# A change to a kernel

A Trainium2 kernel in raw Bass. Each change is traced through the code before it is run; then its result is given, and at the end why.

## The kernel

This version passes the check below. Parts that the changes do not touch are left out, as marked.

~~~python
from contextlib import ExitStack
import numpy as np
import concourse.bass as bass
from concourse import mybir
F32 = mybir.dt.float32
BF16 = mybir.dt.bfloat16
ALU = mybir.AluOpType
ACT = mybir.ActivationFunctionType
AX_X = mybir.AxisListType.X
P = 128
BATCH, T, C = 2, 2048, 256
H, HD = 16, 16
KC = C // P
CH = 512
NCH = T // CH
TILES = CH // P
OFFSETS = list(range(41)) + [128, 96, 384]
J = len(OFFSETS)
NEAR = 41
PAD = 384
GRP, HG = 4, H // 4
SLOT = 32
# ... lines 23 to 26 left out
BANK_J = 16
BANKS = [min(BANK_J, J - BANK_J * k) for k in range((J + BANK_J - 1) // BANK_J)]
# ... lines 29 to 31 left out
KROWS = 6 * HD
PRODUCTS = [(c, bank, r, g) for c in range(KC) for bank in range(len(BANKS)) for r in range(4)
            for g in range(BANKS[bank] // 4)]
# ... lines 35 to 41 stand in the diff
    SUMMED.append((ON_POOL[:_n].count(False), ON_POOL[:_n].count(True)))
END = len(PRODUCTS)
HEAD_ORDER = [2, 3, 0, 1]
HEAD_BANK = [0, 1, 6, 7]
QUADS = []
for _m, (_c, _bank, _r, _g) in enumerate(PRODUCTS):
    if _g == 0:
# ... lines 49 to 56 stand in the diff
           (END, "qk", 13), (END, "qk", 14), (END, "qk", 15), (END, "v", 0), (END, "v", 1), (END, "v", 2),
           (END, "v", 3)]
DVE_TAIL = [(17, "add", 0), (24, "center", 0), (29, "inverse", 0), (33, "normalise", 0), (43, "update", 0),
            (48, "center", 1), (54, "inverse", 1), (56, "normalise", 1), (74, "rope", 0), (80, "rope", 1),
            (87, "rope", 2), (END, "rope", 3)]
# ... lines 62 to 67 stand in the diff
    OC = INTER // P
    with ExitStack() as ctx:
        sb = lambda n, s, d: ctx.enter_context(nc.sbuf_tensor(n, s, d))
        sem = lambda n: ctx.enter_context(nc.semaphore(n))
        w1 = sb("w1", [P, 2, OC, C], F32)
        w2 = sb("w2", [P, 2, OC, C], F32)
        b1s = sb("b1s", [P, 2, OC], F32)
        b2s = sb("b2s", [1, 2, C], F32)
# ... lines 76 to 80 left out
        loaded = [sem("fold_loaded0"), sem("fold_loaded1")]
        mm_done, evac, stored = sem("fold_mm"), sem("fold_evac"), sem("fold_stored")
        start, weighted, acc_step = sem("fold_start"), sem("fold_weighted"), sem("fold_acc_step")
        block = ctx.enter_context(nc.Block())
        @block.sync
        def _(sp):
            with sp.Fori(0, NG // 2) as i:
                for s in range(2):
# ... lines 89 to 93 left out
                    sp.dma_start(b2s[:, s], b2[g].unsqueeze(0)).then_inc(loaded[s], 16)
        @block.tensor
        def _(pe):
            pe.wait_ge(start, 1)
            pe.sem_inc(mm_done, 2)
            with pe.Fori(0, NG // 2) as i:
                for s in range(2):
# ... lines 101 to 107 left out
                    pe.matmul(ps[0:1, s, 2, 0:C], column[:, :], acc[:, s, :], start=True, stop=True).then_inc(mm_done, 1)
# ... lines 109 to 131 left out
        def _(act):
# ... lines 133 to 139 left out
            act.dma_start(bc_d[0].unsqueeze(0), bc[:, 1]).then_inc(stored, 16)
            act.wait_ge(stored, 64 + 32 * NG + 32)
class LayerNorm:
    def __init__(self, sb, sem, PS, ones, spread, eps):
        self.PS, self.ones, self.spread, self.eps = PS, ones, spread, eps
# ... lines 145 to 149 left out
        (self.mean_ps, self.centered, self.squared, self.var_ps, self.sd_ready, self.rs_ready, self.rs_ps,
         self.xn_ready) = (sem(n) for n in ("mean_ps", "centered", "squared", "var_ps", "sd_ready", "rs_ready",
# ... lines 152 to 154 left out
    def mean(self, pe, banks, x):
        for k in range(KC):
            mm = pe.matmul(self.PS[:, banks[0], :], self.ones[:, :], x[:, k, :], start=(k == 0), stop=(k == KC - 1))
        mm.then_inc(self.mean_ps, 1)
# ... lines 159 to 164 left out
    def var(self, pe, n, banks):
        pe.wait_ge(self.squared, n)
        for k in range(KC):
            for q in range(TILES):
                mm = pe.matmul(self.PS[SLOT * q:SLOT * (q + 1), banks[1], 0:P], self.ones[:, 0:SLOT],
                               self.sq[:, k, q * P:(q + 1) * P], start=(k == 0), stop=(k == KC - 1))
        mm.then_inc(self.var_ps, 1)
    def root(self, act, n, banks):
        act.wait_ge(self.var_ps, n)
        act.activation(self.sd[:, :], self.PS[:, banks[1], 0:P], ACT.Sqrt, bias=self.eps[:, 0:1]).then_inc(self.sd_ready, 1)
# ... lines 175 to 177 left out
    def back(self, pe, n, banks):
        pe.wait_ge(self.rs_ready, n)
        for q in range(TILES):
            mm = pe.matmul(self.PS[:, banks[0], q * P:(q + 1) * P], self.spread[:, q, :], self.rs[:, :],
                           start=True, stop=True)
        mm.then_inc(self.rs_ps, 1)
    def normalise(self, dve, n, banks):
        dve.wait_ge(self.rs_ps, n)
        dve.tensor_tensor(self.xn[:, :, :], self.xm[:, :, :], self.wide(banks[0]), ALU.mult).then_inc(self.xn_ready, 1)
def local_stage(nc, I, D):
    with ExitStack() as ctx:
        sb = lambda n, s, d: ctx.enter_context(nc.sbuf_tensor(n, s, d))
        sem = lambda n: ctx.enter_context(nc.semaphore(n))
        PS = ctx.enter_context(nc.psum_tensor("PSa", [P, 8, CH], F32))
        TP = PS[:, 3, :].bitcast(BF16).rearrange("p (h t) -> p h t", h=8)
        ones = sb("ones", [P, P], F32)
        spread = sb("spread", [P, TILES, P], F32)
        eps = sb("eps", [P, 1], F32)
        ident = sb("ident", [P, P], F32)
# ... lines 197 to 212 stand in the diff
        cosc = sb("cosc", [P, CH], F32)
        sinc = sb("sinc", [P, CH], F32)
        mtc = sb("mtc", [P, KC, C], F32)
        bcc = sb("bcc", [P, KC], F32)
# ... lines 217 to 223 stand in the diff
        attn = sb("attn", [P, H, J], F32)
        rest = sb("rest", [P, H, NEAR], F32)
        parts = sb("parts", [P, H, PARTS, NEAR], BF16)
# ... lines 227 to 238 stand in the diff
        qparts = sb("qparts", [P, 2, PARTS, CH], BF16)
        vb = sb("vb", [P, TILES, H, SLOT], F32)
        first_ld = sem("first_ld")
# ... lines 242 to 248 stand in the diff
        prod_p_ready, prod_p_used = sem("prod_p_ready"), sem("prod_p_used")
        sc_sb, l_ps, lg_ready = sem("sc_sb"), sem("l_ps"), sem("lg_ready")
        lg_shifted, exp_ready, attn_ready = sem("lg_shifted"), sem("exp_ready"), sem("attn_ready")
        part_cast, rest_ready, parts_ready = sem("part_cast"), sem("rest_ready"), sem("parts_ready")
        tp_ps, tp_sb, sp_ps, a_sb = sem("tp_ps"), sem("tp_sb"), sem("sp_ps"), sem("a_sb")
        far_step, far_ready, pv_ps, o_sb = sem("far_step"), sem("far_ready"), sem("pv_ps"), sem("o_sb")
        y_ps, ffn_ps, x_updated, dve_step = sem("y_ps"), sem("ffn_ps"), sem("x_updated"), sem("dve_step")
        qkb_ps, qkb_read, rope_cast, rope_rest, qparts_ready = (
            sem("qkb_ps"), sem("qkb_read"), sem("rope_cast"), sem("rope_rest"), sem("qparts_ready"))
        qparts_stored = [sem("qparts_stored0"), sem("qparts_stored1")]
        vb_ps, vb_sb = sem("vb_ps"), sem("vb_sb")
        ln = LayerNorm(sb, sem, PS, ones, spread, eps)
        xn, xn_ready = ln.xn, ln.xn_ready
        HEAD_BANKS, TAIL_BANKS = (0, 1), (4, 5)
        head_ln = lambda h: h * 3 + 1
# ... lines 264 to 270 stand in the diff
                sp.dma_start(dst, src).then_inc(const_ld, 16)
            sp.dma_start(xh[:, :, :], I["xT"][:, CH:2 * CH].rearrange("(k p) t -> p k t", p=P)).then_inc(head_ld, 16)
            sp.dma_start(spread[:, :, :], I["spread"]).then_inc(first_ld, 16)
            sp.dma_start(wqkv[:, :, :], I["wqkv"].rearrange("(k p) n -> p k n", p=P)).then_inc(first_ld, 16)
            const(hmask[:, :], I["hmask"])
            const(ident[:, :], I["ident"])
            const(identb[:, :], I["identb"])
            const(band[:, :], I["band"])
# ... lines 279 to 295 stand in the diff
                sp.dma_start(xc[:, :, :], I["xT"][:, cols].rearrange("(k p) t -> p k t", p=P)).then_inc(tail_ld, 16)
                sp.dma_start(cosc[:, :], I["cosT"][:, cols]).then_inc(tail_ld, 16)
                sp.dma_start(sinc[:, :], I["sinT"][:, cols]).then_inc(tail_ld, 16)
# ... lines 299 to 301 left out
            def tail_stores(s):
                cols = bass.ds(s * CH, CH)
# ... lines 304 to 308 left out
            with sp.Fori(0, BATCH) as b:
                with sp.Fori(0, NCH) as n:
                    it = b * NCH + n
# ... lines 312 to 322 stand in the diff
                                 .rearrange("(k p) t -> p k t", p=P)).then_inc(head_ld, 16)
                    tail_stores(it)
            sp.wait_ge(v_sb, NG * 2 + 2)
            tail_loads(NG)
            tail_stores(NG)
            sp.wait_ge(pad_stored, 16 * BATCH)
            sp.wait_ge(x_stored, 16 * (NG + 1) + 16)
            for u in range(2):
                sp.wait_ge(qparts_stored[u], 32 * (NG + 1))
            sp.wait_ge(vb_stored, 16 * (NG + 1))
# ... lines 333 to 339 stand in the diff
            pool.memset(sj[:, :, :], 0.0).then_inc(filled, 1)
            pool.memset(vb[:, :, :, :], 0.0).then_inc(filled, 1)
            pool.wait_ge(filled, 4)
            pool.memset(vb[:, :, :, HD:HD + 1], 1.0).then_inc(filled, 1)
            pool.wait_ge(const_ld, 16 * N_CONST)
            pool.tensor_scalar(se_w[:, :], se_t[:, :], HD ** -0.5, HD ** -0.5, ALU.mult, ALU.add).then_inc(made, 1)
            pool.wait_ge(made, 1)
            for r in range(4):
                view = sj[:, :, :].rearrange("p (a r) (s h) -> p a r s h", r=4, s=4)[:, :, r, r, :]
# ... lines 349 to 386 stand in the diff
                                i.then_inc(far_step, 1)
                                pool.wait_ge(far_step, t * 5 + 2 * f + 1)
                        pool.sem_inc(far_ready, 1)
        @block.tensor
        def _(pe):
            pe.wait_ge(filled, 5)
            pe.wait_ge(first_ld, 32)
            def head_qk(h, p):
# ... lines 395 to 397 left out
                for k in range(KC):
                    mm = pe.matmul(PS[:, HEAD_BANK[p], :], wqkv[:, k, u * P:(u + 1) * P], xn[:, k, :],
                                   start=(k == 0), stop=(k == KC - 1))
                mm.then_inc(qk_ps, 1)
            def head_v(h, s):
                if s % 2 == 0:
                    pe.wait_ge(qk_sb, h * 4 + (1 + s // 2))
                for k in range(KC):
                    mm = pe.matmul(PS[:, s // 2, (s % 2) * C:(s % 2 + 1) * C], xn[:, k, s * P:(s + 1) * P],
                                   wqkv[:, k, 2 * C:3 * C], start=(k == 0), stop=(k == KC - 1))
                mm.then_inc(v_ps, 1)
            def tail(s, step, i):
# ... lines 410 to 419 stand in the diff
                    ln.mean(pe, TAIL_BANKS, xc)
                elif step == "var":
                    ln.var(pe, tail_ln(s, i), TAIL_BANKS)
                elif step == "back":
                    ln.back(pe, tail_ln(s, i), TAIL_BANKS)
                elif step == "ffn":
# ... lines 426 to 428 left out
                    mm = pe.matmul(PS[:, 2 + m, :], mtc[:, k, m * P:(m + 1) * P], xn[:, k, :],
                                   start=(k == 0), stop=(k == KC - 1))
                    if k == KC - 1:
                        mm.then_inc(ffn_ps, 1)
                elif step == "qk":
                    u, half, k = i // 4, i // 2 % 2, i % 2
# ... lines 435 to 438 left out
                    mm = pe.matmul(PS[:, (2, 4, 2, 0)[u] + half, :], (wqkv_b, wrot)[half][:, k, u * P:(u + 1) * P], xn[:, k, :],
                                   start=(k == 0), stop=(k == KC - 1))
                    if i % 4 == 3:
                        mm.then_inc(qkb_ps, 1)
                else:
                    if i == 2:
                        pe.wait_ge(vb_sb, s * 2 + 1)
                    for k in range(KC):
                        mm = pe.matmul(PS[:, 6, (i % 2) * C:(i % 2 + 1) * C], xn[:, k, i * P:(i + 1) * P],
                                       wqkv_b[:, k, 2 * C:3 * C], start=(k == 0), stop=(k == KC - 1))
                    mm.then_inc(vb_ps, 1)
            def scores_to_tokens(it, u, c):
                if c == 0 and u == 0:
                    pe.wait_ge(sc_sb, it * 6 + 6)
                    pe.wait_ge(qkb_read, it * 4 + 3)
                else:
                    pe.wait_ge(lg_ready, (it * TILES + u) * 2 + c)
# ... lines 456 to 460 left out
            def weights_to_offsets(t, half):
                if half == 0:
                    pe.wait_ge(parts_ready, t + 1)
                pe.wait_ge(tp_sb, t * 2 + half)
# ... lines 465 to 478 left out
            pe.wait_ge(const_ld, 16 * N_CONST)
            pe.wait_ge(made, 5)
            with pe.Fori(0, BATCH) as b:
                with pe.Fori(0, NCH) as n:
                    it = b * NCH + n
                    for quad in QUADS:
                        c, bank, r, _ = PRODUCTS[quad[0]]
                        unit = c * len(BANKS) + bank
                        if r == 0:
                            if unit >= 2:
                                pe.wait_ge(sc_sb, it * 6 + (unit - 1))
                            else:
                                pe.wait_ge(v_sb, it * 2 + (unit + 1))
                        on_dve = [RANK[m] for m in quad if not ON_POOL[m]]
                        on_pool = [RANK[m] for m in quad if ON_POOL[m]]
                        if on_dve:
                            pe.wait_ge(prod_d_ready, it * N_DVE + (on_dve[-1] + 1))
# ... lines 496 to 504 stand in the diff
                    for c in range(KC):
                        scores_to_tokens(it, 0, c)
                    for step, i in steps_at(PE_TAIL, END):
                        tail(it, step, i)
                    for u in range(TILES):
                        t = it * TILES + u
                        for half in range(2):
                            weights_to_offsets(t, half)
# ... lines 513 to 517 left out
                        for q in range(6):
# ... lines 519 to 523 left out
                            for tt in range(first, min(first + 32, P if q < 4 else NEAR - 1)):
                                a = (2 * P - 1 - tt) if q < 4 else (P - 1 - tt)
                                mm = pe.matmul(PS[:, 4 + q % 3, (tt - first) * H:(tt - first + 1) * H],
                                               band[:, a:a + P], parts_t[:, :, tt], start=True, stop=True)
                            mm.then_inc(sp_ps, 1)
# ... lines 529 to 532 left out
                        elif u == 1:
                            ln.var(pe, head_ln(it + 1), HEAD_BANKS)
                        elif u == TILES - 1:
# ... lines 536 to 538 left out
                        if u == TILES - 1:
                            head_qk(it + 1, 2)
                        if u == 0:
# ... lines 542 to 558 stand in the diff
                                head_v(it + 1, s)
                            pe.wait_ge(o_sb, t + 1)
                            head_qk(it + 1, 3)
            for m in range(END + 1):
                for step, i in steps_at(PE_TAIL, m):
                    tail(NG, step, i)
        @block.scalar
        def _(act):
            act.wait_ge(filled, 5)
            QKD = [D["q_d"], D["k_d"]]
            def head_out(h, col, p):
                act.wait_ge(qk_ps, h * 4 + (p + 1))
                u = HEAD_ORDER[p]
                dst = qT[:, u, :] if u < 2 else kT[:, u - 2, bass.ds(col, CH)]
# ... lines 573 to 585 stand in the diff
            def tail(s, step, i):
                if step == "square":
                    ln.square(act, tail_ln(s, i))
                elif step == "root":
                    ln.root(act, tail_ln(s, i), TAIL_BANKS)
                elif step == "cast":
                    for part in range(2):
                        cast_part(s, i, part)
                elif step == "store":
                    act.wait_ge(qparts_ready, s * 4 + i + 1)
                    dst = QKD[i // 2][:, (i % 2) * P:(i % 2 + 1) * P, bass.ds(s * CH, CH)]
                    act.dma_start(dst.rearrange("s p t -> p s t"), qparts[:, i % 2, :, :]).then_inc(qparts_stored[i % 2], 16)
            def values_out(s, i):
                act.wait_ge(vb_stored, s * 16)
                act.wait_ge(vb_ps, s * 4 + (2 * i + 2))
                act.copy(vb[:, 2 * i:2 * i + 2, :, 0:HD],
                         PS[:, 6, :].rearrange("p (s h d) -> p s h d", s=2, d=HD)).then_inc(vb_sb, 1)
# ... lines 603 to 608 left out
            def casts(t):
                act.wait_ge(attn_ready, t + 1)
                act.wait_ge(tp_ps, t * 2)
                act.copy(parts[:, :, 0, :], attn[:, :, 0:NEAR]).then_inc(part_cast, 1)
                act.wait_ge(rest_ready, t + 1)
                act.copy(parts[:, :, 1, :], rest[:, :, :]).then_inc(part_cast, 1)
            def band_out(t, q):
                act.wait_ge(sp_ps, t * 6 + (q + 1))
                nt = 32 if q < 5 else NEAR - 1 - 32
                dst = a0[:, :, 32 * q:32 * q + 32] if q < 4 else a1[:, :, 32 * (q - 4):32 * (q - 4) + nt]
                act.copy(dst, PS[:, 4 + q % 3, 0:nt * H].rearrange("p (t h) -> p h t", h=H)).then_inc(a_sb, 1)
# ... lines 620 to 623 left out
            act.wait_ge(pad_stored, 16 * BATCH)
            for s in range(2):
                head_v_out(0, s)
            with act.Fori(0, BATCH) as b:
                with act.Fori(0, NCH) as n:
# ... lines 629 to 641 left out
                    for u in range(TILES):
# ... lines 643 to 655 left out
                        elif u == TILES - 2:
                            ln.root(act, head_ln(it + 1), HEAD_BANKS)
                        elif u == TILES - 1:
                            for p in range(3):
                                head_out(it + 1, next_col, p)
# ... lines 661 to 667 stand in the diff
                    head_out(it + 1, next_col, 3)
            for m in range(END):
# ... lines 670 to 678 left out
        def _(dve):
            dve.wait_ge(filled, 5)
# ... lines 681 to 684 left out
            def tail(s, step, i):
                if step == "add":
                    dve.wait_ge(tail_ld, s * TAIL_LOADS + TAIL_LOADS)
                    dve.wait_ge(y_ps, s * 2 + 2)
                    dve.tensor_tensor(xc[:, :, :], xc[:, :, :], PS[:, 2:2 + KC, :], ALU.add).then_inc(x_updated, 1)
# ... lines 690 to 697 left out
                elif step == "update":
                    dve.wait_ge(ffn_ps, s * 2 + 2)
                    for m in range(KC):
                        last = dve.scalar_tensor_tensor(out=xc[:, m, :], in0=PS[:, 2 + m, :], scalar=bcc[:, m:m + 1],
# ... lines 702 to 706 left out
            def rotation(s, i):
# ... lines 708 to 711 left out
                dve.tensor_tensor(rope_b[:, :], PS[:, bank + 1, :], sinc[:, :], ALU.mult).then_inc(qkb_read, 1)
                dve.wait_ge(qkb_read, s * 4 + (i + 1))
                dve.tensor_tensor(rope_q[:, :], rope_a[:, :], rope_b[:, :], ALU.add).then_inc(rope_done, 1)
                dve.wait_ge(rope_done, s * 4 + (i + 1))
# ... lines 716 to 718 left out
                dve.wait_ge(rope_cast, s * 8 + (2 * i + 1))
                dve.tensor_tensor(rope_a[:, :], rope_q[:, :], qparts[:, i % 2, 0, :], ALU.subtract).then_inc(rope_rest, 1)
# ... lines 721 to 731 stand in the diff
                    i = dve.tensor_reduce(red[:, 0, 8 * c:8 * c + 8], lg[:, c].rearrange("p j h -> p h j"), AX_X, ALU.max)
                then(i)
                for c in range(KC):
                    i = dve.tensor_tensor(lg[:, c], lg[:, c],
                                          red[:, 0, 8 * c:8 * c + 8].unsqueeze(1).broadcast_to([P, J, 8]), ALU.subtract)
# ... lines 737 to 756 left out
            dve.wait_ge(const_ld, 16 * N_CONST)
            with dve.Fori(0, BATCH) as b:
                with dve.Fori(0, NCH) as n:
# ... lines 760 to 766 left out
                    for m, (c, bank, r, g) in enumerate(PRODUCTS):
                        if (bank, r, g) == (0, 0, 0):
                            dve.wait_ge(qk_sb, it * 4 + 3 + c)
                        if not ON_POOL[m]:
                            if k >= RING:
                                dve.wait_ge(prod_d_used, it * N_DVE + (k - RING + 1))
                            off = OFFSETS[BANK_J * bank + 4 * g + r]
                            dve.tensor_tensor(prod_d[:, k % RING, :], PS[:, HEAD_BANK[2 + c], :],
                                              kT[:, c, bass.ds(n * CH + (PAD - off), CH)], ALU.mult).then_inc(prod_d_ready, 1)
                            k += 1
# ... lines 777 to 783 stand in the diff
                        t = it * TILES + u
                        for half in range(2):
                            dve.wait_ge(tp_ps, t * 2 + (half + 1))
# ... lines 787 to 793 stand in the diff
                            ln.center(dve, head_ln(it + 1), HEAD_BANKS, xh)
                        elif u == TILES - 2:
                            ln.inverse(dve, head_ln(it + 1))
                        elif u == TILES - 1:
# ... lines 798 to 802 left out
def full_attention(nc, D):
# ... lines 804 to 824 left out
    with ExitStack() as ctx:
        sb = lambda n, s, d: ctx.enter_context(nc.sbuf_tensor(n, s, d))
        sem = lambda n: ctx.enter_context(nc.semaphore(n))
        ps_s = ctx.enter_context(nc.psum_tensor("ps_s", [P, 2, 2, CH], F32))
        ps_m = ctx.enter_context(nc.psum_tensor("ps_m", [P, 3, CH], F32))
        ps_o = ctx.enter_context(nc.psum_tensor("ps_o", [P, CH], F32))
# ... lines 831 to 845 left out
        k0_ld, q0_ld = sem("c_k0_ld"), sem("c_q0_ld")
        (const_ld, filled, qk_ld, qk_ready, va_ld, vb_ld, vc_ld, s_ps, p_ready, pv_done, m_ps, m_read, nm_step,
         nmp_ready, nmt_sb, neg_ld, o_ps, o_sb, orc_ready, on_ready, o_stored) = (sem("c_" + n) for n in (
# ... lines 849 to 882 left out
        def _(pool):
# ... lines 884 to 887 left out
            def load_qk(b, g, G):
                rows = bass.ds(g * (GRP * HD), GRP * HD)
# ... lines 890 to 936 left out
        def _(pe):
# ... lines 938 to 956 left out
            def sums(x, pos, part, n=None):
                if part == 0:
                    pe.wait_ge(o_sb, (x if n is None else n) + 1)
                    for q in range(TILES):
                        mm = pe.matmul(ps_m[SLOT * q:SLOT * (q + 1), pos % 3, 0:P], sel[:, :], ou[:, q * P:(q + 1) * P],
                                       start=True, stop=True)
                else:
                    pe.wait_ge(orc_ready, (x if n is None else n) + 1)
                    for q in range(TILES):
                        mm = pe.matmul(ps_m[:, pos % 3, q * P:(q + 1) * P], spread[:, q, :], orc[:, :],
# ... lines 967 to 972 left out
            def weigh(kt, ready):
                pe.wait_ge(p_ready, ready)
                for j in range(GRP):
                    mm = pe.matmul(ps_o[SLOT * j:SLOT * (j + 1), :], vg[:, kt, j, :], pr[:, kt % 2, j, :],
# ... lines 977 to 988 left out
            def iteration(x, steps, plan, q, slot, group, sets, groups):
                pos = 0
                pe.wait_ge(neg_ld, x * 16)
                for kk in range(KT):
# ... lines 993 to 997 left out
                    for pair in range(2):
                        pe.wait_ge(p_ready, x * (2 * KT) + (2 * kk + pair + 1 - 2 * KT))
                        for jj in range(2):
                            j = 2 * pair + jj
                            mm = pe.matmul(ps_s[:, pair, jj, :],
# ... lines 1003 to 1129 left out
def final_stage(nc, I, D, out):
    with ExitStack() as ctx:
        sb = lambda n, s, d: ctx.enter_context(nc.sbuf_tensor(n, s, d))
        sem = lambda n: ctx.enter_context(nc.semaphore("f_" + n))
        PS = ctx.enter_context(nc.psum_tensor("PSf", [P, 8, CH], F32))
# ... lines 1135 to 1137 left out
        wo = sb("f_wo", [P, HG, C], F32)
        xc = sb("f_xc", [P, 2, KC, CH], F32)
        oT = sb("f_oT", [P, 2, HG, CH], F32)
        mtc = sb("f_mtc", [P, 2, KC, C], F32)
        bcc = sb("f_bcc", [P, 2, KC], F32)
        filled, const_ld, y_ps, x_added, ffn_ps, x_updated = (
            sem(n) for n in ("filled", "const_ld", "y_ps", "x_added", "ffn_ps", "x_updated"))
# ... lines 1145 to 1175 left out
        def _(pe):
            pe.sem_inc(y_ps, 4)
            def project(i, s, m):
                if m == 0:
                    pe.wait_ge(o_ld[s], i * (16 * HG) + 16 * HG)
                for g in range(HG):
                    mm = pe.matmul(PS[:, 2 * s + m, :], wo[:, g, m * P:(m + 1) * P], oT[:, s, g, :],
                                   start=(g == 0), stop=(g == HG - 1))
                mm.then_inc(y_ps, 1)
            def pair(i, last):
                for s in range(2):
# ... lines 1187 to 1198 left out
                    for m in range(KC):
                        for k in range(KC):
                            mm = pe.matmul(PS[:, 6 + m, :], mtc[:, s, k, m * P:(m + 1) * P], ln.xn[:, k, :],
                                           start=(k == 0), stop=(k == KC - 1))
                        mm.then_inc(ffn_ps, 1)
            pe.wait_ge(filled, 2)
# ... lines 1205 to 1211 left out
        def _(act):
            act.dma_start(spread[:, :, :], I["spread"]).then_inc(const_ld, 16)
            act.wait_ge(filled, 2)
# ... lines 1215 to 1223 left out
        def _(dve):
            def add(i, s):
                dve.wait_ge(rest_ld[s], i * 48 + 48)
                dve.wait_ge(y_ps, i * 4 + (2 * s + 6))
                dve.tensor_tensor(xc[:, s], xc[:, s], PS[:, 2 * s:2 * s + KC, :], ALU.add).then_inc(x_added, 1)
            def pair(i, last):
                for s in range(2):
# ... lines 1231 to 1237 left out
                    for m in range(KC):
                        last_op = dve.scalar_tensor_tensor(out=xc[:, s, m, :], in0=PS[:, 6 + m, :], scalar=bcc[:, s, m:m + 1],
                                                           in1=xc[:, s, m, :], op0=ALU.add, op1=ALU.add)
                    last_op.then_inc(x_updated, 1)
            add(0, 0)
            with dve.Fori(0, PAIRS - 1) as i:
                pair(i, False)
            pair(PAIRS - 1, True)
def build(nc, I, out):
    dram = lambda n, s, d: nc.dram_tensor(n, s, d, kind="Internal").ap()
# ... lines 1248 to 1254 stand in the diff
        "k_d": dram("k_d", (PARTS, C, CH + BATCH * T), BF16),
        "o_d": dram("o_d", (2 + BATCH * HG * NCH, P, CH), F32),
        "identb": I["identb"],
        "one_rows": I["one_rows"],
        "sel": I["sel"],
        "spread": I["spread"],
# ... lines 1261 to 1265 left out
def constants():
# ... lines 1267 to 1275 left out
    vmask = np.where(t.T[:, :, None] >= np.array(OFFSETS)[None, None, :], f(0), np.finfo(f).min).astype(f)
# ... lines 1277 to 1280 left out
    return {
# ... lines 1282 to 1287 left out
        "spread": (p[:, None, None] == (SLOT * np.arange(TILES)[None, :, None] + 8 * (p[None, None, :] // SLOT))).astype(f),
    }
def kernel(**inputs):
    import concourse.bacc as bacc
    from concourse.bass_utils import run_bass_kernel_spmd
    a = {k[3:]: np.asarray(v) for k, v in inputs.items()}
    tokens = BATCH * T
# ... lines 1295 to 1303 stand in the diff
        **constants(),
    }
    arrays = {n: np.ascontiguousarray(v) for n, v in arrays.items()}
    nc = bacc.Bacc("TRN2", target_bir_lowering=False, num_devices=1)
    I = {n: nc.dram_tensor("in_" + n, v.shape, mybir.dt.from_np(v.dtype), kind="ExternalInput").ap()
         for n, v in arrays.items()}
    out = nc.dram_tensor("out_T", (C, tokens), F32, kind="ExternalOutput").ap()
# ... lines 1311 to 1313 left out
~~~

## The check

Each version is built for the chip and then run in the instruction-level simulator with its race detector on. The run must end, and the outputs must be finite and agree with the reference within bounds. A version can fail by a data race, a semaphore race, a deadlock, NaN or inf, wrong values, a read of memory that it has not written, or a refusal by the build. The simulator fills memory that was never written with NaN and refuses most reads of bytes that still belong to an earlier tile.

## Change 1, to the kernel above

~~~diff
--- before.py
+++ after.py
@@ -35,7 +35,7 @@
 POOL_SHARE = 42
 ON_POOL = [(k * POOL_SHARE) % len(PRODUCTS) < POOL_SHARE for k in range(len(PRODUCTS))]
 N_DVE, N_POOL = ON_POOL.count(False), ON_POOL.count(True)
-RING = 8
+RING, RING_P = 8, 7
 SUMMED = []
 for _unit in range(KC * len(BANKS)):
     _n = sum(1 for c, bank, _, _ in PRODUCTS if c * len(BANKS) + bank <= _unit)
@@ -49,8 +49,7 @@
         QUADS.append([])
     QUADS[-1].append(_m)
 RANK = [ON_POOL[:_m].count(ON_POOL[_m]) for _m in range(END)]
-PE_TAIL = [(0, "y", 0), (1, "y", 1), (2, "y", 2), (3, "y", 3), (4, "y", 4), (5, "y", 5), (6, "y", 6),
-           (7, "y", 7), (19, "mean", 0), (26, "var", 0), (28, "back", 0), (33, "ffn", 0), (35, "ffn", 1),
+PE_TAIL = [(0, "y", 0), (1, "y", 1), (2, "y", 2), (3, "y", 3), (19, "mean", 0), (26, "var", 0), (28, "back", 0), (33, "ffn", 0), (35, "ffn", 1),
            (37, "ffn", 2), (39, "ffn", 3), (44, "mean", 1), (50, "var", 1), (54, "back", 1), (57, "qk", 0),
            (59, "qk", 1), (61, "qk", 2), (63, "qk", 3), (66, "qk", 4), (68, "qk", 5), (70, "qk", 6),
            (72, "qk", 7), (75, "qk", 8), (77, "qk", 9), (79, "qk", 10), (81, "qk", 11), (END, "qk", 12),
@@ -62,6 +61,8 @@
 ACT_TAIL = [(16, "scores", 0), (26, "square", 0), (28, "root", 0), (32, "scores", 1), (44, "scores", 2),
             (51, "square", 1), (53, "root", 1), (60, "scores", 3), (75, "cast", 0), (76, "scores", 4),
             (81, "store", 0), (83, "cast", 1), (87, "scores", 5), (87, "store", 1), (87, "cast", 2)]
+def head_slots(v):
+    return v.rearrange("p (n s d) -> p n s d", s=4, d=HD)[:, :, 0:4:3, :]
 def steps_at(table, m):
     return [(step, i) for pos, step, i in table if pos == m]
 def fold_ffn(nc, W1, W2T, b1, b2, mt_d, bc_d):
@@ -197,16 +198,15 @@
         identb = sb("identb", [P, P], BF16)
         band = sb("band", [PARTS * NEAR, EBW], BF16)
         wqkv = sb("wqkv", [P, KC, 3 * C], F32)
-        wo = sb("wo", [P, HG, C], F32)
+        wo = sb("wo", [P, KC, C], F32)
         wqkv_b = sb("wqkv_b", [P, KC, 3 * C], F32)
         wrot = sb("wrot", [P, KC, 2 * C], F32)
         hmask = sb("hmask", [P, 8], F32)
         se_t = sb("se_t", [P, J], F32)
         se_w = sb("se_w", [P, J], F32)
         sj = sb("sj", [P, J, SLOT], F32)
-        pbias = sb("pbias", [P, KC, J, 8], F32)
+        pbias = sb("pbias", [P, KC, len(BANKS)], F32)
         vmask = sb("vmask", [P, T // P, J], F32)
-        bias = sb("bias", [P, KC, J, 8], F32)
         gain = sb("gain", [P, H], F32)
         xh = sb("xh", [P, KC, CH], F32)
         xc = sb("xc", [P, KC, CH], F32)
@@ -217,7 +217,7 @@
         qT = sb("qT", [P, KC, CH], F32)
         kT = sb("kT", [P, KC, PAD + T], F32)
         prod_d = sb("prod_d", [P, RING, CH], F32)
-        prod_p = sb("prod_p", [P, RING, CH], F32)
+        prod_p = sb("prod_p", [P, RING_P, CH], F32)
         sc = sb("sc", [P, 2 * len(BANKS), CH], F32)
         lg = sb("lg", [P, KC, J, 8], F32)
         red = sb("red", [P, 4, H], F32)
@@ -227,12 +227,12 @@
         parts_t = sb("parts_t", [PARTS * NEAR, H, P], BF16)
         a0 = sb("a0", [P, H, P], F32)
         a1 = sb("a1", [P, H, NEAR - 1], F32)
-        vnew = sb("vnew", [P, TILES, H, HD], F32)
-        v7 = sb("v7", [P, TILES + 3, H, HD], F32)
-        v96 = sb("v96", [P, TILES, H, HD], F32)
+        vnew = sb("vnew", [P, TILES, H * SLOT], F32)
+        v7 = sb("v7", [P, TILES + 3, H * SLOT], F32)
+        v96 = sb("v96", [P, TILES, H * SLOT], F32)
         far = sb("far", [P, 2, H, HD], F32)
         fart = sb("fart", [P, H, HD], F32)
-        oT = sb("oT", [P, HG, CH], F32)
+        oT = sb("oT", [P, KC, CH], F32)
         rope_a = sb("rope_a", [P, CH], F32)
         rope_b = sb("rope_b", [P, CH], F32)
         rope_q = sb("rope_q", [P, CH], F32)
@@ -242,7 +242,7 @@
         const_ld, filled, made = sem("const_ld"), sem("filled"), sem("made")
         pad_stored = sem("pad_stored")
         head_ld, tail_ld, v_stored, v_ld = sem("head_ld"), sem("tail_ld"), sem("v_stored"), sem("v_ld")
-        bias_ready, rope_done = sem("bias_ready"), sem("rope_done")
+        rope_done = sem("rope_done")
         x_stored, vb_stored = sem("x_stored"), sem("vb_stored")
         qk_ps, qk_sb, v_ps, v_sb = sem("qk_ps"), sem("qk_sb"), sem("v_ps"), sem("v_sb")
         prod_d_ready, prod_d_used = sem("prod_d_ready"), sem("prod_d_used")
@@ -264,7 +264,7 @@
         tail_ln = lambda s, l: s * 3 + (l + 2)
         block = ctx.enter_context(nc.Block())
         TAIL_LOADS = 16 * 5
-        N_CONST = 10 + 8 + 1
+        N_CONST = 10 + 8
         @block.sync
         def _(sp):
             def const(dst, src):
@@ -279,17 +279,16 @@
             const(wqkv_b[:, :, :], I["wqkv_b"].rearrange("(k p) n -> p k n", p=P))
             const(wrot[:, :, :], I["wrot"].rearrange("(k p) n -> p k n", p=P))
             const(vmask[:, :, :], I["vmask"])
-            const(wo[:, :, :], I["wo"].rearrange("g p n -> p g n"))
+            const(wo[:, :, :], I["wo"].rearrange("(k p) n -> p k n", p=P))
             const(gain[:, :], I["gain"].partition_broadcast(P))
-            for c in range(KC):
-                const(pbias[:, c], I["pos_bias"][:, 8 * c:8 * c + 8].partition_broadcast(P))
+            const(pbias[:, :, :], I["pos_bias"])
             sp.wait_ge(filled, 1)
             for h in range(8):
                 const(se_t[HD * h:HD * (h + 1), :], I["se_t"])
             sp.wait_ge(filled, 2)
             for b in range(BATCH):
                 sp.dma_start(D["v_d"][b, 0:PAD, :].rearrange("(k p) n -> p k n", p=P),
-                             vnew[:, 0:3].rearrange("p k h d -> p k (h d)")).then_inc(pad_stored, 16)
+                             vnew[:, 0:3, :]).then_inc(pad_stored, 16)
             def tail_loads(s):
                 cols = bass.ds(s * CH, CH)
                 sp.wait_ge(x_stored, s * 16 + 16)
@@ -312,11 +311,11 @@
                     sp.wait_ge(v_sb, it * 2 + 2)
                     tail_loads(it)
                     sp.dma_start(D["v_d"][b, bass.ds(n * CH + PAD, CH), :].rearrange("(k p) n -> p k n", p=P),
-                                 vnew[:, :, :, :].rearrange("p k h d -> p k (h d)")).then_inc(v_stored, 16)
+                                 vnew[:, :, :]).then_inc(v_stored, 16)
                     sp.wait_ge(v_stored, it * 16 + 16)
-                    sp.dma_start(v7[:, :, :, :].rearrange("p k h d -> p k (h d)"),
+                    sp.dma_start(v7[:, :, :],
                                  D["v_d"][b, bass.ds(n * CH, CH + PAD), :].rearrange("(k p) n -> p k n", p=P)).then_inc(v_ld, 16)
-                    sp.dma_start(v96[:, :, :, :].rearrange("p k h d -> p k (h d)"),
+                    sp.dma_start(v96[:, :, :],
                                  D["v_d"][b, bass.ds(n * CH + PAD - 96, CH), :].rearrange("(k p) n -> p k n", p=P)).then_inc(v_ld, 16)
                     sp.wait_ge(ln.centered, head_ln(it))
                     sp.dma_start(xh[:, :, :], I["xT"][:, bass.ds(it * CH + 2 * CH, CH)]
@@ -333,7 +332,7 @@
         @block.gpsimd
         def _(pool):
             pool.memset(ones[:, :], 1.0 / C).then_inc(filled, 1)
-            pool.memset(vnew[:, :, :, :], 0.0).then_inc(filled, 1)
+            pool.memset(vnew[:, :, :], 0.0).then_inc(filled, 1)
             pool.memset(kT[:, :, 0:PAD], 0.0)
             pool.memset(eps[:, :], EPS)
             pool.memset(oT[:, :, :], 0.0)
@@ -349,38 +348,32 @@
                 w = se_w[:, :].rearrange("p (a r) -> p a r", r=4)[:, :, r]
                 pool.tensor_tensor(view, w.unsqueeze(2).broadcast_to([P, J // 4, 8]),
                                    hmask[:, :].unsqueeze(1).broadcast_to([P, J // 4, 8]), ALU.mult).then_inc(made, 1)
-            def bias_of(t, tile):
-                pool.wait_ge(lg_ready, t * 2)
-                for c in range(KC):
-                    mask = vmask[:, bass.ds(tile, 1), :].rearrange("p a j -> p (a j)").unsqueeze(2).broadcast_to([P, J, 8])
-                    pool.tensor_tensor(bias[:, c], pbias[:, c], mask, ALU.add).then_inc(bias_ready, 1)
             with pool.Fori(0, BATCH) as b:
                 with pool.Fori(0, NCH) as n:
                     it = b * NCH + n
-                    bias_of(it * TILES, n * TILES)
                     k = 0
                     for m, (c, bank, r, g) in enumerate(PRODUCTS):
                         if (bank, r, g) == (0, 0, 0):
                             pool.wait_ge(qk_sb, it * 4 + 3 + c)
                         if ON_POOL[m]:
-                            if k >= RING:
-                                pool.wait_ge(prod_p_used, it * N_POOL + (k - RING + 1))
+                            if k >= RING_P:
+                                pool.wait_ge(prod_p_used, it * N_POOL + (k - RING_P + 1))
                             off = OFFSETS[BANK_J * bank + 4 * g + r]
-                            pool.tensor_tensor(prod_p[:, k % RING, :], qT[:, c, :],
+                            pool.tensor_tensor(prod_p[:, k % RING_P, :], qT[:, c, :],
                                                kT[:, c, bass.ds(n * CH + (PAD - off), CH)], ALU.mult).then_inc(prod_p_ready, 1)
                             k += 1
                     pool.wait_ge(v_ld, it * 32 + 32)
                     for u in range(TILES):
                         t = it * TILES + u
-                        if u < TILES - 1:
-                            bias_of(t + 1, n * TILES + (u + 1))
                         pool.wait_ge(attn_ready, t + 1)
                         if u >= 2:
                             pool.wait_ge(pv_ps, t - 1)
                         for f, src in enumerate((v7[:, u + 2], v96[:, u], v7[:, u])):
                             w = attn[:, :, NEAR + f:NEAR + f + 1].broadcast_to([P, H, HD])
+                            w = w.rearrange("p (n s) d -> p n s d", s=2)
                             dst = far[:, u % 2, :, :] if f == 0 else fart[:, :, :]
-                            pool.tensor_tensor(dst, w, src[:, :, :], ALU.mult).then_inc(far_step, 1)
+                            dst = dst.rearrange("p (n s) d -> p n s d", s=2)
+                            pool.tensor_tensor(dst, w, head_slots(src), ALU.mult).then_inc(far_step, 1)
                             if f:
                                 pool.wait_ge(far_step, t * 5 + 2 * f)
                                 i = pool.tensor_tensor(far[:, u % 2, :, :], far[:, u % 2, :, :], fart[:, :, :], ALU.add)
@@ -410,10 +403,10 @@
                 if step == "y":
                     if i == 0:
                         pe.wait_ge(o_sb, s * TILES)
-                    m, g = i // HG, i % HG
-                    mm = pe.matmul(PS[:, 2 + m, :], wo[:, g, m * P:(m + 1) * P], oT[:, g, :],
-                                   start=(g == 0), stop=(g == HG - 1))
-                    if g == HG - 1:
+                    m, k = i // KC, i % KC
+                    mm = pe.matmul(PS[:, 2 + m, :], wo[:, k, m * P:(m + 1) * P], oT[:, k, :],
+                                   start=(k == 0), stop=(k == KC - 1))
+                    if k == KC - 1:
                         mm.then_inc(y_ps, 1)
                 elif step == "mean":
                     pe.wait_ge(x_updated, s * 2 + (1 + i))
@@ -496,9 +489,9 @@
                         if on_pool:
                             pe.wait_ge(prod_p_ready, it * N_POOL + (on_pool[-1] + 1))
                         for g, m in enumerate(quad):
-                            rhs, used = (prod_p, prod_p_used) if ON_POOL[m] else (prod_d, prod_d_used)
+                            rhs, ring, used = (prod_p, RING_P, prod_p_used) if ON_POOL[m] else (prod_d, RING, prod_d_used)
                             pe.matmul(PS[SLOT * g:SLOT * (g + 1), unit % 2, :], sj[:, BANK_J * bank + 4 * g + r, :],
-                                      rhs[:, RANK[m] % RING, :], start=(r == 0), stop=(r == 3)).then_inc(used, 1)
+                                      rhs[:, RANK[m] % ring, :], start=(r == 0), stop=(r == 3)).then_inc(used, 1)
                         for m in quad:
                             for step, i in steps_at(PE_TAIL, m):
                                 tail(it, step, i)
@@ -542,17 +535,20 @@
                             pe.wait_ge(v_ld, it * 32 + 32)
                         pe.wait_ge(far_ready, t + 1)
                         pe.wait_ge(o_sb, t)
-                        for g in range(HG):
-                            for step in range(3):
-                                for jh in range(GRP):
-                                    h = GRP * g + jh
-                                    out = PS[SLOT * jh:SLOT * jh + HD, 7, g * P:(g + 1) * P]
-                                    if step == 0:
-                                        pe.matmul(out, v7[:, u + 3, h, :], a0[:, h, :], start=True, stop=False)
-                                    elif step == 1:
-                                        pe.matmul(out[:, 0:NEAR - 1], v7[:, u + 2, h, :], a1[:, h, :], start=False, stop=False)
-                                    else:
-                                        mm = pe.matmul(out, far[:, u % 2, h, :], ident[:, :], start=False, stop=True)
+                        for c in range(KC):
+                            for step in range(2):
+                                for odd in range(2):
+                                    for pair in range(GRP):
+                                        h = 8 * c + 2 * pair + odd
+                                        out = PS[SLOT * pair:SLOT * (pair + 1), 7, c * P:(c + 1) * P]
+                                        v = slice(SLOT * h, SLOT * (h + 1))
+                                        if step == 0:
+                                            pe.matmul(out, v7[:, u + 3, v], a0[:, h, :], start=(odd == 0), stop=False)
+                                        else:
+                                            pe.matmul(out[:, 0:NEAR - 1], v7[:, u + 2, v], a1[:, h, :], start=False, stop=False)
+                            mm = pe.matmul(PS[:, 7, c * P:(c + 1) * P],
+                                           far[:, u % 2, 8 * c:8 * c + 8, :].rearrange("p h d -> p (h d)"), ident[:, :],
+                                           start=False, stop=True)
                         mm.then_inc(pv_ps, 1)
                         if u == TILES - 1:
                             for s in range(TILES):
@@ -573,13 +569,16 @@
                 act.copy(dst, PS[:, HEAD_BANK[p], :]).then_inc(qk_sb, 1)
             def head_v_out(h, s):
                 act.wait_ge(v_ps, h * 4 + (2 * s + 2))
-                act.copy(vnew[:, 2 * s:2 * s + 2, :, :],
-                         PS[:, s, :].rearrange("p (s h d) -> p s h d", s=2, d=HD)).then_inc(v_sb, 1)
+                for i in range(2):
+                    cp = act.copy(head_slots(vnew[:, 2 * s + i, :]),
+                                  PS[:, s, i * C:(i + 1) * C].rearrange("p (n s d) -> p n s d", s=2, d=HD))
+                cp.then_inc(v_sb, 1)
             def scores_out(it, unit):
                 act.wait_ge(prod_d_used, it * N_DVE + SUMMED[unit][0])
                 act.wait_ge(prod_p_used, it * N_POOL + SUMMED[unit][1])
                 rows = 8 * BANKS[unit % 3]
-                act.copy(sc[0:rows, unit, :], PS[0:rows, unit % 2, :]).then_inc(sc_sb, 1)
+                act.activation(sc[0:rows, unit, :], PS[0:rows, unit % 2, :], ACT.Identity,
+                               bias=pbias[0:rows, unit // 3, unit % 3:unit % 3 + 1]).then_inc(sc_sb, 1)
             def cast_part(s, i, part):
                 act.wait_ge(rope_rest, s * 8 + (2 * i + 1 + part))
                 act.copy(qparts[:, i % 2, part, :], (rope_q, rope_a)[part][:, :]).then_inc(rope_cast, 1)
@@ -661,7 +660,7 @@
                         act.wait_ge(pv_ps, t + 1)
                         act.wait_ge(y_ps, it * 2 + 2)
                         act.copy(oT[:, :, u * P:(u + 1) * P],
-                                 PS[:, 7, :].rearrange("p (g t) -> p g t", g=HG)).then_inc(o_sb, 1)
+                                 PS[:, 7, 0:C].rearrange("p (k t) -> p k t", k=KC)).then_inc(o_sb, 1)
                     act.wait_ge(v_stored, it * 16 + 16)
                     for s in range(2):
                         head_v_out(it + 1, s)
@@ -721,11 +720,10 @@
                 yield
                 dve.wait_ge(rope_cast, s * 8 + (2 * i + 2))
                 dve.tensor_tensor(qparts[:, i % 2, 2, :], rope_a[:, :], qparts[:, i % 2, 1, :], ALU.subtract).then_inc(qparts_ready, 1)
-            def add_bias(t, c):
+            def add_mask(t, tile, c):
                 dve.wait_ge(l_ps, t * 2 + (c + 1))
-                dve.wait_ge(bias_ready, t * 2 + (c + 1))
-                dve.tensor_tensor(lg[:, c].rearrange("p j h -> p (j h)"), PS[:, 2, 0:8 * J],
-                                  bias[:, c].rearrange("p j h -> p (j h)"), ALU.add).then_inc(lg_ready, 1)
+                mask = vmask[:, bass.ds(tile, 1), :].rearrange("p a j -> p (a j)").unsqueeze(2).broadcast_to([P, J, 8])
+                dve.tensor_tensor(lg[:, c], PS[:, 2, 0:8 * J].rearrange("p (j h) -> p j h", h=8), mask, ALU.add).then_inc(lg_ready, 1)
             def softmax(t, then, meanwhile=iter(())):
                 dve.wait_ge(lg_ready, t * 2 + 2)
                 for c in range(KC):
@@ -777,7 +775,7 @@
                         for step, i in steps_at(DVE_TAIL, m):
                             tail(it, step, i)
                     for c in range(KC):
-                        add_bias(it * TILES, c)
+                        add_mask(it * TILES, n * TILES, c)
                     softmax(it * TILES, then)
                     last_rotation = rotation(it, 3)
                     for u in range(TILES):
@@ -787,7 +785,7 @@
                             dve.wait_ge(sp_ps, t * 6)
                             dve.tensor_copy(parts_t[:, 8 * half:8 * half + 8, :], TP[0:PARTS * NEAR]).then_inc(tp_sb, 1)
                             if u < TILES - 1:
-                                add_bias(t + 1, half)
+                                add_mask(t + 1, n * TILES + (u + 1), half)
                         if u < TILES - 1:
                             softmax(t + 1, then, last_rotation)
                         if u == 0:
@@ -1248,7 +1246,7 @@
     D = {
         "mt_d": dram("mt_d", (1 + NG, C, C), F32),
         "bc_d": dram("bc_d", (1 + NG, C), F32),
-        "v_d": dram("v_d", (BATCH, PAD + T, C), F32),
+        "v_d": dram("v_d", (BATCH, PAD + T, H * SLOT), F32),
         "vb_d": dram("vb_d", (CH + BATCH * T, H * SLOT), F32),
         "x_d": dram("x_d", (C, CH + BATCH * T), F32),
         "q_d": dram("q_d", (PARTS, C, CH + BATCH * T), BF16),
@@ -1295,9 +1293,11 @@
     wqkv_b = a["attn_b_Wqkv"]
     turned = (np.arange(2 * C) // HD) * HD + (np.arange(2 * C) + HD // 2) % HD
     tiled = lambda w: np.pad(w.reshape(HG, GRP, HD, C), ((0, 0), (0, 0), (0, SLOT - HD), (0, 0))).reshape(HG, P, C)
+    pos = np.pad(a["attn_a_pos_bias"], ((0, BANK_J * len(BANKS) - J), (0, 0)))
+    pos_rows = pos.reshape(len(BANKS), BANK_J, KC, 8).transpose(0, 1, 3, 2)
     arrays = {
         "xT": np.pad(a["attn_a_x"].reshape(tokens, C).T, ((0, 0), (CH, CH))),
-        "wqkv": a["attn_a_w_qkv"], "wo": tiled(a["attn_a_w_out"]), "pos_bias": a["attn_a_pos_bias"],
+        "wqkv": a["attn_a_w_qkv"], "wo": a["attn_a_w_out"], "pos_bias": pos_rows.reshape(len(BANKS), P, KC).transpose(1, 2, 0),
         "se_t": a["attn_a_scale_embed"].T, "gain": a["attn_a_if_gain"],
         "wqkv_b": wqkv_b, "wrot": wqkv_b[:, turned], "wo_b": tiled(a["attn_b_Wo"]),
         "W1": a["ffn_W1"], "W2T": a["ffn_W2"].transpose(0, 2, 1), "b1": a["ffn_b1"].reshape(NG, INTER // P, P).transpose(0, 2, 1), "b2": a["ffn_b2"],
~~~

### Trace

1. The hunks in order.
- `RING_P = 7` sizes the `prod_p` ring.
- `PE_TAIL` keeps four "y" steps.
- `head_slots` is new.
- `wo`, `pbias` and `oT` shrink and `bias` goes. `vnew`, `v7` and `v96` become 32 columns per head.
- `bias_ready` goes and `N_CONST` becomes 18.
- The loads of `wo` and `pbias` and the moves through `v_d` are reshaped.
- Pool loses `bias_of`, uses `RING_P`, and reads v through `head_slots`.
- PE: "y" contracts over `KC`; the ring index and the PV product in bank 7 are rewritten.
- ACT: `head_v_out` makes two copies, `scores_out` adds a bias, and the `oT` copy reads `0:C`.
- DVE: `add_bias` becomes `add_mask`.
- Host: `v_d`, `wo` and `pos_bias` change shape.

2. Ring. Pool's rank 7 writes slot 0 after `prod_p_used >= it*42 + 1`, and rank 41 writes slot 6 after `+35`. PE reads `RANK[m] % 7` through `ring`. One quad has at most four products, fewer than seven slots. Do ranks 0 to 6 of the next trip, which have no such wait, overwrite unread slots? Pool has by then passed `attn_ready` for the last tile. That needs the logits, hence `scores_out`, which waits for `prod_p_used` up to `SUMMED[unit][1]`. All 42 uses are done.

3. Removed wait. `bias_of` took `pool.wait_ge(lg_ready, t * 2)`, which protected `bias`, now gone. Pool's later work is held by `qk_sb`, `v_ld` and `attn_ready`. `bias_ready` had also ordered DVE tile t+1 behind pool's far work of t-1. `bias_of(t + 1)` stood before the far work of t, so it never protected `attn` of tile t. The lines that do are left out and unchanged. Within the far work, `far_step` still gains five per tile, as `t * 5` expects.

4. Constants. `hmask`, `ident`, `identb`, `band`, `wqkv_b`, `wrot`, `vmask`, `wo`, `gain` and `pbias` make ten, plus eight `se_t` loads: 18. `N_CONST` matches.

5. Position bias. 44 rows are padded to 48, reshaped to (3,16,2,8), transposed to (bank, j, h, c), then to (3,128,2) and (128,2,3), the shape of `pbias`. A score row is 32g + 8r + h = 8(4g+r) + h, the same as 8j + h. `scores_out` takes column `unit // 3`, `unit % 3` with unit = 3c + bank. Bank 2 has 12 offsets, so 96 rows on both sides. The scale is already inside `sj`, so adding afterwards keeps the former sum. Does ACT read `pbias` before it lands? The printed ACT lines have no `const_ld` wait. PE waits `const_ld, 16 * N_CONST` before its first product, and ACT waits `prod_d_used` from those matmuls, so the load precedes the read.

6. Mask. DVE waits for `const_ld` before its loop. The mask view is [P,44,8] with step 0 in the last dimension, PS is [P,44,8], and `lg[:, c]` agrees. One tensor input is in PSUM, which is allowed. `lg_ready` still gains two per tile. Tile numbers run from `n*4` to `n*4+3`, as in the pool version.

7. V layout. `head_slots` splits 512 columns into n=8, s=4, d=16 and takes s = 0 and 3. Head 2n starts at column 64n and head 2n+1 at 64n+48. In the 32-column slot of head h, even heads fill the lower half and odd heads the upper. Other columns come from the memset of `vnew`, before `filled` reaches 2. The pad store waits for that, ACT waits for `filled, 5` and `pad_stored`, and no later copy touches the zeros. `v_d` has 512 columns, so zeros travel into `v7` (7 blocks from 896 rows) and `v96`.

8. `head_v_out` increments `v_sb` only on its second copy. Can SP's store see the first one unfinished? The Trainium skill's PSUM page states that ScalarE's queue is strict FIFO, and the two copies are successive ACT operations with the increment on the later one's completion. `v_sb` keeps two per trip. The source is [P,8,2,16] and so is the destination.

9. Far terms. `w` split as (n s) gives head 2n+s, matching `head_slots`. The operand has three free dimensions, steps 64, 48 and 1, which fits a tensor_tensor's three 3-D patterns. All operands are in SBUF, legal for pool.

10. PV accumulation, c=0. Step 0 with odd=0 issues pairs 0 to 3 with `start=True`, each clearing bank 7 in its own quadrant and writing 32 rows, the upper 16 zero. Odd=1 adds with `start=False`; bits are set, so rows 16 to 31 receive the odd head and the lower rows gain zero. Step 1 adds 40 columns. The last matmul adds `far` transposed over 128 partitions; its row 16(h-8c)+d equals 32·pair + 16·odd + d. Does c=1 `start=True` damage c=0? It clears the whole bank's bits in each quadrant, but not data. As the skill's PSUM page has it, only bits clear, and the c=0 columns receive no further matmul. The final matmul of c=1 sees bits set on columns 128 to 255 everywhere. `pv_ps` rises once per tile, on the last matmul.

11. Output. `oT[:, k]` row p is feature 128k+p, so plain `wo` as "(k p) n" matches. "y" i=0..3 gives m=0,0,1,1 and increments `y_ps` twice per trip, as `s * 2 + 2` needs. Bank 3 is now written from position 2 instead of 4. Is the old TP content still being read? Step i=0 waits `o_sb, s * TILES`, behind the PV of the last tile, which needs `a0` and so `parts_t`. Closed. The `oT` overwrite still waits `y_ps, it * 2 + 2`, and the first trip reads memset zeros.

12. Space. Freed: 2816 (`bias`), 2792 (`pbias`), 2048 (`wo`), 2048 (`prod_p`), 4096 (`oT`) = 13800. Added: 4096 + 7168 + 4096 = 15360. Net growth is 1560 bytes. Summing printed tensors after the change gives about 197.8 kB, with `band` taken near 510 bytes; LayerNorm's `xm`, `xn`, `sq`, `sd` and `rs`, with shapes inferred from use, add 13312. That is about 211.1 kB against about 208 KiB. It fits by under 2 KiB, and an eighth slot would not. Some declarations are left out, so the total is near-complete, not proven.

13. Reuse of `v7`: SP waits `v_sb, it * 2 + 2`. The ACT copies need `v_ps`, which PE issues behind the prior PV matmuls, themselves behind `far_ready`. The order remains.

14. No fault was found. The riskiest new access is the shared accumulation of two heads in one quadrant, closed by `start=(odd == 0)` with odd outside pair and by the zero half-slots. The remaining doubt is the narrow SBUF margin. The forecast is a pass.

Verdict before the run: it passes the check (chance of passing: 86 in 100).

### Result

The version passed the check. It also gave the right result on a Trainium2 chip.

## Why change 1 passed

A near version read memory that it had not written, or went out of bounds:

~~~text
RuntimeError: Attempt to read data for sbuf tensor oT (id: 55) accessed memory that's uninitialized
~~~

From that version to this one:

~~~diff
--- before.py
+++ after.py
@@ -336,4 +336,5 @@
             pool.memset(kT[:, :, 0:PAD], 0.0)
             pool.memset(eps[:, :], EPS)
+            pool.memset(oT[:, :, :], 0.0)
             pool.memset(sj[:, :, :], 0.0).then_inc(filled, 1)
             pool.memset(vb[:, :, :, :], 0.0).then_inc(filled, 1)
~~~

The easiest place to break is the first read of `oT`. The tail runs one chunk behind the head, so trip 0 runs it on a dummy chunk. Its "y" step waits `pe.wait_ge(o_sb, s * TILES)`, which is 0 when s = 0 and holds nothing back. The four "y" matmuls then read `oT[:, k, :]`. ACT cannot have filled it: its copy into `oT` waits `pe`'s result through `act.wait_ge(y_ps, it * 2 + 2)`, that is 2, the two increments those matmuls make. On every schedule the read comes first.

`pool.memset(oT[:, :, :], 0.0)` is what defines those bytes. It has no increment. The later `sj` memset on the same queue carries one, and PE waits `filled, 5`.

The near version differs only by lacking that line, and its message names `oT` as uninitialized; the "y" matmul as reader is likely. The new layout makes the line look removable, since ACT copies all 128 partitions of both `KC` blocks and no padding rows remain. The dummy trip still needs it. The rule, define bytes before the first read, comes from the check and the message; the order comes from the code. The old passing kernel had the same memset. What the near version would do on a chip was not run.

The trace in hindsight. The forecast was right. Step 11 decided it: it has "the first trip reads memset zeros" together with the `y_ps` wait on the overwrite, which are the facts the near run tests. It gave them one clause, and step 14 ranked the shared accumulation as riskier. One input of step 12 is false: it takes `band` near 510 bytes, but `band[:, a:a + P]` with `a = 2 * P - 1 - tt` reaches column 383 at `tt` = 0, so the BF16 tensor needs at least 766 bytes; its conclusion, a fit by under 2 KiB with no room for an eighth slot, survives. Recounted: 42 pool products, rank 41 in slot 6 after 35, 18 constants, and 13800 bytes freed against 15360 added, net 1560. The printed tensors sum to 197762 with `band` at 510 bytes and to 198018 with it at 766, and then with 13312 for LayerNorm to 211330 of about 212,800. That sum rests on left-out lines and inferred shapes, as does the closing of `attn` in step 3. The result settles the space doubt for the build.

To carry over. When a change packs a buffer so that real writes cover it fully, check whether a pipelined loop's first, dummy trip still reads it behind a wait for 0 before keeping or dropping its memset.
